# A change to a kernel

A Trainium2 kernel in raw Bass. Each change is traced through the code before it is run; then its result is given, and at the end why.

## The inputs

From the reference program:

~~~python
kernel_name = 'mk_decoder_postln_d1_seqx_r8_bbb4d6'
~~~

The reference program's inputs, by name, type and shape:

~~~text
x: float32 [16, 128, 128]
ctx_1024: float32 [16, 128, 128]
L0_attn_ln_gamma: float32 [128]
L0_attn_ln_beta: float32 [128]
L0_attn_w_qkv: float32 [128, 3072]
L0_attn_w_out: float32 [1024, 128]
L0_attn_b_out: float32 [128]
L0_ffn_gate_w: float32 [128, 8]
L0_ffn_gate_b: float32 [8]
L0_ffn_w1: float32 [8, 128, 512]
L0_ffn_b1: float32 [8, 512]
L0_ffn_w2: float32 [8, 512, 128]
L0_ffn_b2: float32 [8, 128]
L0_ffn_ln_g: float32 [128]
L0_ffn_ln_b: float32 [128]
~~~

## The kernel

This version passes the check below. Parts that the changes do not touch are left out, as marked.

~~~python
import math
from contextlib import ExitStack
import concourse.bass as bass
from concourse import mybir
F32 = mybir.dt.float32
F32R = mybir.dt.float32r
U32 = mybir.dt.uint32
I32 = mybir.dt.int32
ALU = mybir.AluOpType
ACT = mybir.ActivationFunctionType
AX = mybir.AxisListType
B, N, D = 16, 128, 128
H, HD = 16, 64
PAIRS = H // 2
QUADS = H // 4
E, F = 8, 512
FT = F // 128
CHUNK = 512
EPS = 1e-5
INV_TEMP = 1.0 / 0.9
CROSS_SCALE = float(D) ** -0.5
CHUNKS = [0, 2 * CHUNK, CHUNK, 3 * CHUNK, 4 * CHUNK, 5 * CHUNK]
# ... lines 23 to 31 stand in the diff
ALL_TILES = sum(TILES)
STRIDE = [2048, 1024]
ROWS = [E * S for S in STRIDE]
TAKEN = ALL_TILES * SLOTS
W = D + E
FULL = [T // SLOTS for T in TOKENS]
SCATTERED = [32 * (n1 - n0) for n0, n1 in ROUTED]
# ... lines 39 to 46 stand in the diff
def made(count, most):
    return min(count, most)
# ... lines 49 to 51 left out
    def has(self, k):
        return 0 <= self.b + k < B
# ... lines 54 to 58 left out
def after(eng, sem, count):
    if count > 0:
        eng.wait_ge(sem, count)
def decoder_kernel(nc, x, ctx_kv, ln_gamma, ln_beta, w_qkv, w_out, b_out, gate_w, gate_b,
                   w1, b1, w2, b2, ffn_g, ffn_b, rope, masks, route, out):
    with ExitStack() as stack:
        def sb(name, shape, dt=F32):
            return stack.enter_context(nc.sbuf_tensor(name, shape, dt))
        def sem(name):
            return stack.enter_context(nc.semaphore(name))
        x_slots = [nc.dram_tensor(f"x_slots_{g}", (ROWS[g], W), F32, kind="Internal").ap() for g in range(2)]
        y_tokens = nc.dram_tensor("y_tokens", (TAKEN + 2 * B * N, D), F32, kind="Internal").ap()
# ... lines 71 to 88 left out
        iota8 = routes[:, 0:E]
# ... lines 90 to 102 left out
        ffng_bc = sb("ffng_bc", [128, D])
# ... lines 104 to 106 left out
        half = sb("half", [128, 1])
        euler = sb("euler", [128, 1])
# ... lines 109 to 115 left out
        x_all = sb("x_all", [128, B, W])
# ... lines 117 to 140 left out
        y2 = sb("y2", [128, D])
        x2T = sb("x2T", [128, 2, N])
# ... lines 143 to 149 stand in the diff
        carried = sb("carried", [128, E])
        row_e = sb("row_e", [128, 8, E])
        row_p = sb("row_p", [128, 2, 8, E])
        row_f = sb("row_f", [128, 2, 8])
        rows = sb("rows", [128, 2, B], U32)
# ... lines 155 to 164 left out
        expert_of = [sb(f"expert_of_{g}", [1, TILES[g]], I32) for g in range(2)]
        row_of = [sb(f"row_of_{g}", [1, TILES[g]], I32) for g in range(2)]
# ... lines 167 to 169 left out
        g_sb = sb("g_sb", [128, 2, FT, SLOTS])
# ... lines 171 to 177 stand in the diff
                self.stats = sb(name + "_stats", [128, tiles, 6])
                self.mv = sb(name + "_mv", [128, tiles, 2])
                self.veps = sb(name + "_veps", [128, tiles])
                self.rstd = sb(name + "_rstd", [128, tiles])
                self.s_stats = sem(name + "_stats_made")
                self.s_mv = sem(name + "_moments_made")
# ... lines 184 to 208 stand in the diff
        s_bout = sem("b_out_loaded")
# ... lines 210 to 237 left out
        s_cdots = sem("cross_dots_masked")
# ... lines 239 to 255 left out
        s_biased = sem("x_biased")
# ... lines 257 to 268 stand in the diff
        s_rsteps = [sem(f"row_{c}_steps_done") for c in range(len(ROUTED))]
        s_rows = sem("rows_made")
        s_tsteps = [sem(f"tile_list_{g}_steps_done") for g in range(2)]
        s_tiles = sem("tile_list_made")
        s_scattered = [sem(f"x2_scattered_{c}") for c in range(len(ROUTED))]
# ... lines 274 to 282 left out
        s_paired = [sem(f"pairs_loaded_{k}") for k in range(len(SETS))]
        s_gated = sem("first_expert_gated")
        s_mixed = sem("experts_mixed")
# ... lines 286 to 292 stand in the diff
            return v.rearrange("(a n) -> a n", a=1).to_broadcast([128, v.shape[0]])
        def group_of(u):
            g = 0 if u < TILES[0] else 1
            return g, u - FIRST[g]
        @block.sync
        def _(sp):
            x_t = x.rearrange("b p d -> p b d")
            sp.dma_start(x_all[:, 0:2, 0:D], x_t[:, 0:2, :]).then_inc(s_x[0], 16)
            for c, col in enumerate(CHUNKS):
                sp.dma_start(wqkv_in[c], w_qkv[:, col:col + CHUNK]).then_inc(s_wqkv[c], 16)
# ... lines 303 to 313 left out
            def clear(g, lo, per):
                dst = x_slots[g][lo:lo + 128 * per].rearrange("(p r) d -> p (r d)", p=128)
# ... lines 316 to 340 left out
            def load(u):
# ... lines 342 to 347 left out
                sp.dma_start(x_in[:, n, :], x_slots[g][bass.ds(row, SLOTS), :]).then_inc(s_x_in[n], 16)
                after(sp, s_h, 2 * (u - W_RING) + 2)
                sp.dma_start(w1_in[:, u % W_RING, :], w1.rearrange("e d f -> (e d) f")[bass.ds(e * D, D), :]
                             ).then_inc(s_w1_in[u % W_RING], 16)
            def scattered(tiles):
                for n in range(Y_RING):
                    sp.wait_ge(s_y_out[n], 16 * len(range(n, tiles, Y_RING)))
            def pair(k):
                n0, n1 = SETS[k]
                src = y_tokens[TAKEN + 2 * N * n0:TAKEN + 2 * N * n1].rearrange("(n p j) d -> p n (j d)", p=N, j=2)
# ... lines 358 to 364 stand in the diff
                sp.wait_ge(s_scattered[c], SCATTERED[c])
            for u in range(LEAD):
                load(u)
# ... lines 368 to 388 stand in the diff
            for dst, src in [(ident[:, :], masks[0]), (vec_rows[0:1, :], ln_gamma.rearrange("(a n) -> a n", a=1)),
                             (vec_rows[1:2, :], ln_beta.rearrange("(a n) -> a n", a=1)),
                             (vec_rows[2:2 + E * FT, :], b1.rearrange("e (f p) -> (e f) p", p=128))]:
                act.dma_start(dst, src).then_inc(s_first, 16)
            def wqkv_high(c):
                act.wait_ge(s_wqkv[c], 16)
                act.activation(wqkv_hi[:, c, :], wqkv_in[c], ACT.Copy).then_inc(s_wqkv_hi, 1)
# ... lines 396 to 401 left out
            def gelu(u, which, e):
                act.wait_ge(s_h, 2 * u + which + 1)
                for j in range(2):
                    f = 2 * which + j
                    ins = act.activation(g_sb[:, u % 2, f, :], h_ps[which][:, j * SLOTS:(j + 1) * SLOTS], ACT.Gelu,
# ... lines 407 to 447 left out
            def iteration(t):
# ... lines 449 to 459 left out
                if t.has(2):
                    after(act, s_proj, 6 * (b + 1))
                    for xn in (xn_f, xn_hi):
                        act.activation(xn[:, t.ring(2), :], turn_ps[:, 2 * N:3 * N], ACT.Identity, bias=beta,
                                       scale=gamma).then_inc(s_xn, 1)
# ... lines 465 to 494 left out
                if t.has(-2):
                    act.wait_ge(s_cprobsT, b - 1)
                    act.activation(cprobsT[:, :], turn_ps[:, 0:N], ACT.Copy).then_inc(s_cprobsT_sb, 1)
                if t.has(1):
                    after(act, s_pv, 2 * b)
                    for j in range(2):
                        act.wait_ge(s_proj, 6 * (b + 1) + 5 + j)
                        act.activation(v_sb[:, t.ring(1), j * CHUNK:(j + 1) * CHUNK], proj_ps[j],
# ... lines 503 to 510 stand in the diff
            def wqkv_low(c):
# ... lines 512 to 520 stand in the diff
                g = GROUP_OF[c]
                pool.wait_ge(s_rows, c + 1)
                pool.wait_ge(s_cleared[g], CLEARED)
                pool.indirect_dma_start(out=x_slots[g], out_offset=bass.IndirectOffsetOnAxis(ap=rows[:, j, n:n + 1], axis=0),
                                        in_=x_all[:, n, :], in_offset=None).then_inc(s_scattered[c], 16)
            def rotate(b, c):
                pool.wait_ge(s_roped, 4 * b + c + 1)
                after(pool, s_rotT, 4 * b + c - 1)
# ... lines 529 to 532 left out
                pool.tensor_tensor(o[:, :, 1, :], co[:, :, 1, :], si[:, :, 0, :], ALU.add).then_inc(s_rot, 1)
            def normalise(b, t):
                pool.wait_ge(s_rden, 4 * b + t + 1)
                pool.tensor_tensor(probs[:, t, :, :], probs[:, t, :, :],
                                   rden[:, t, :].unsqueeze(2).to_broadcast([128, 4, N]),
                                   ALU.mult).then_inc(s_probs, 1)
            def shift(c):
                n0, n1 = ROUTED[c]
# ... lines 541 to 546 stand in the diff
                pool.indirect_dma_start(out=y_tokens, out_offset=bass.IndirectOffsetOnAxis(ap=y_to[:, n, :], axis=0),
                                        in_=y_out[:, n, :], in_offset=None).then_inc(s_y_out[n], 16)
# ... lines 549 to 560 stand in the diff
                b = t.b
                if t.has(-1):
                    normalise(b - 1, 3)
                if t.has(-3):
                    norm_2.root(pool, b - 2)
# ... lines 566 to 595 left out
                if t.has(2):
# ... lines 597 to 599 left out
                    pool.tensor_tensor(x_all[:, b + 2, 0:D], x_all[:, b + 2, 0:D], bout_bc[:, :], ALU.add).then_inc(s_biased, 1)
                drain(b, 3)
# ... lines 602 to 624 stand in the diff
            for buf in sums:
                dve.memset(buf[:, 0:PAD, :], 0.0)
            def rope_products(b, c):
                dve.wait_ge(s_proj, 6 * b + c + 1)
                after(dve, s_rot, 4 * b + c - 1)
                p = proj_ps[c % 2].rearrange("p (h j) -> p h j", j=HD)
                for kind, dst in ((COS, rope_cos), (SIN, rope_sin)):
                    table = ropes[:, c % 2, kind, :].unsqueeze(1).to_broadcast([128, CHUNK // HD, HD])
                    ins = dve.tensor_tensor(dst[:, c % 2, :].rearrange("p (h j) -> p h j", j=HD), p, table, ALU.mult)
                ins.then_inc(s_roped, 1)
# ... lines 635 to 638 left out
            def recip(b, t):
                dve.wait_ge(s_exp, 4 * b + t + 1)
                dve.reciprocal(rden[:, t, :], den[:, t, :]).then_inc(s_rden, 1)
# ... lines 642 to 645 left out
            def normed(norm, n, dst, src):
                dve.wait_ge(norm.s_rstd, n)
                return dve.tensor_scalar(dst, src, norm.mv[:, 0, 0:1], norm.rstd[:, 0:1], ALU.subtract, ALU.mult)
# ... lines 649 to 695 stand in the diff
                dve.wait_ge(s_rank, c + 1)
                if COUNTED[c]:
# ... lines 698 to 715 stand in the diff
                dve.wait_ge(s_tsteps[g], 2)
                dve.tensor_reduce(tiles_of[:, :], filled[:, :, 0:K], AX.X, ALU.add).then_inc(s_tsteps[g], 1)
                dve.wait_ge(s_tsteps[g], 3)
                dve.tensor_tensor(ends_p[:, :, :], upto, tiles_of[:, :].unsqueeze(1).to_broadcast([1, E, E]),
# ... lines 720 to 725 stand in the diff
                dve.wait_ge(s_tsteps[g], 6)
                dve.tensor_reduce(tile_e[:, 0:T], past[:, 0:T, :], AX.X, ALU.add)
                dve.tensor_tensor(past_p[:, 0:T, :], past[:, 0:T, :], tiles_of[:, :].unsqueeze(1).to_broadcast([1, T, E]),
                                  ALU.mult).then_inc(s_tsteps[g], 1)
# ... lines 730 to 735 stand in the diff
                dve.wait_ge(s_tsteps[g], 9)
                dve.scalar_tensor_tensor(tile_s[:, 0:T], tile_e[:, 0:T], float(STRIDE[g]), tile_r[:, 0:T], ALU.mult,
# ... lines 738 to 752 stand in the diff
                if t == 0:
# ... lines 754 to 756 left out
                after(dve, s_y_out[n], 16 * (u // Y_RING))
# ... lines 758 to 781 stand in the diff
                dve.wait_ge(s_wqkv_hi, c + 1)
                dve.tensor_tensor(wqkv_lo[:, c, :], wqkv_in[c], wqkv_hi[:, c, :],
                                  ALU.subtract).then_inc(s_wqkv_lo[0], 1)
            def iteration(t):
# ... lines 786 to 792 left out
                if t.has(-3):
                    dve.wait_ge(s_cross, b - 2)
                    dve.wait_ge(s_crden, b - 2)
                    dve.scalar_tensor_tensor(y2[:, :], small_ps, cden[:, 1:2], x1[:, t.ring(-3), :], ALU.mult,
                                             ALU.add).then_inc(s_y2, 1)
                    dve.wait_ge(s_y2, b - 2)
                    norm_2.moments(dve, [y2[:, :]])
# ... lines 800 to 804 left out
                if t.has(0):
# ... lines 806 to 813 stand in the diff
                    recip(b, 1)
                if t.has(-2):
                    dve.wait_ge(s_dots, b - 1)
                    dve.tensor_tensor(cdots[:, :], small_ps, cmask[:, :], ALU.add).then_inc(s_cdots, 1)
                    dve.wait_ge(s_cdots, b - 1)
                    dve.tensor_reduce(cneg[:, 0:1], cdots[:, :], AX.X, ALU.max, negate=True).then_inc(s_cmax, 1)
                    dve.wait_ge(s_cmax, b - 1)
                    dve.tensor_scalar(cneg[:, 1:2], cneg[:, 0:1], CROSS_SCALE, None, ALU.mult).then_inc(s_cneg, 1)
                drain(b, 1)
                if t.has(0):
# ... lines 824 to 831 stand in the diff
                    dve.wait_ge(s_x[0 if b + 3 < 2 else 1], 16)
                    norm_x.moments(dve, [x_all[:, b + 3, 0:D]])
# ... lines 834 to 837 left out
                if t.has(-1):
                    dve.wait_ge(s_attn, b)
                    dve.wait_ge(s_biased, b)
                    dve.tensor_tensor(y1[:, :], small_ps, x_all[:, b - 1, 0:D], ALU.add).then_inc(s_y1, 1)
                    dve.wait_ge(s_y1, b)
                    norm_1.moments(dve, [y1[:, :]])
# ... lines 844 to 851 stand in the diff
                if t.has(-1):
                    normed(norm_1, b, x1[:, t.ring(-1), :], y1[:, :]).then_inc(s_x1, 1)
                if t.has(-2):
                    dve.wait_ge(s_cexp, b - 1)
                    dve.reciprocal(cden[:, 1:2], cden[:, 0:1]).then_inc(s_crden, 1)
# ... lines 857 to 868 left out
                    dve.wait_ge(s_const, CONSTS)
# ... lines 870 to 942 stand in the diff
            pe.transpose(probsT_ps[:, 0:2 + E * FT], vec_rows[:, :], ident[0:2 + E * FT, 0:2 + E * FT]).then_inc(s_vecT, 1)
            def project(b, r, c):
                if c == 0:
                    pe.wait_ge(s_xn_lo, b + 1)
                if c < 2:
                    after(pe, s_v, 2 * b + c - 1)
                else:
                    pe.wait_ge(s_roped, 4 * b + c - 1)
                if b == 0:
                    engine = 0 if c in VECTOR_LOWS else 1
                    pe.wait_ge(s_wqkv_lo[engine], (VECTOR_LOWS, POOL_LOWS)[engine].index(c) + 1)
# ... lines 954 to 960 left out
            def transpose_rot(b, c):
# ... lines 962 to 971 left out
                for p in range(4):
                    ins = pe.transpose(turn_ps[:, p * N:(p + 1) * N], rot[:, c % 2, p * 128:(p + 1) * 128], ident[:, :])
                ins.then_inc(s_rotT, 1)
            def turn_three(t):
# ... lines 976 to 979 left out
                if t.has(-2):
# ... lines 981 to 983 left out
                    ins = pe.transpose(turn_ps[:, N:2 * N], ctx_in[:, t.ring(-2), :], ident[:, :])
                if t.has(2):
                    pe.wait_ge(s_xc, b + 3)
                    ins = pe.transpose(turn_ps[:, 2 * N:3 * N], xc[:, t.ring(2), :], ident[:, :])
                ins.then_inc(s_turned, 1)
            def scores(b, r, t):
                pe.wait_ge(s_rotT_sb, 4 * b + (2 if t < 2 else 4))
                after(pe, s_exp, 4 * b + t - 1)
                for j in range(4):
                    pair, side = head_of(t, j)
                    rows_ = slice(HD * side, HD * side + HD)
                    ins = pe.matmul(score_ps[t % 2][:, j * N:(j + 1) * N], rotT[rows_, r, 0, pair, :],
                                    rotT[rows_, r, 1, pair, :], start=True, stop=True)
                ins.then_inc(s_scores, 1)
            def transpose_probs(b, t):
                pe.wait_ge(s_probs, 4 * b + t + 1)
                after(pe, s_probsT_sb, 4 * b + t)
                for j in range(4):
                    ins = pe.transpose(probsT_ps[:, j * N:(j + 1) * N], probs[:, t, j, :], ident[:, :])
                ins.then_inc(s_probsT, 1)
            def values(b, r, o):
# ... lines 1005 to 1007 left out
                for j in range(8):
                    quad = 2 * o + j % 2
                    pair, side = head_of(quad, j // 2)
                    h = 2 * pair + side
                    ins = pe.matmul(pv_ps[HD * side:HD * side + HD, (j // 2) * N:(j // 2 + 1) * N],
# ... lines 1013 to 1022 left out
            def ranks(c):
                n0, n1 = ROUTED[c]
                k = n1 - n0
                at, count, steps = SUMS[c]
                summed = sums[steps % 2]
                pe.wait_ge(s_summed, c + 1)
                before = summed[:, at - 1:at - 1 + k, :].rearrange("p n e -> p (n e)")
                for j in range(2):
                    chosen = hot[:, j, n0:n1, :].rearrange("p n e -> p (n e)")
                    pe.matmul(rank_ps[:, 0:k * E], earlier[:, :], chosen, start=(j == 0), stop=False)
                ins = pe.matmul(rank_ps[:, 0:k * E], ones[:, :], before, start=False, stop=True)
                if COUNTED[c]:
                    ins = pe.matmul(count_ps, ones[:, :], summed[:, PAD + count - 1, :], start=True, stop=True)
                ins.then_inc(s_rank, 1)
# ... lines 1037 to 1052 left out
            def expert_out(u, which, e):
# ... lines 1054 to 1058 left out
                for j in range(2):
                    f = 2 * which + j
                    ins = pe.matmul(oe_ps[u % 2], g_sb[:, u % 2, f, :], w2_sb[:, bass.ds(e * F + f * D, D)],
# ... lines 1062 to 1091 left out
            def iteration(t):
# ... lines 1093 to 1136 left out
                if t.has(-1):
                    pe.wait_ge(s_heads, 2 * b)
# ... lines 1139 to 1150 stand in the diff
                    turned_copied(b)
                    pe.transpose(turn_ps[:, 0:N], x_all[:, b - 3, 0:D], ident[:, :]).then_inc(s_x2T, 1)
# ... lines 1153 to 1160 left out
                if t.has(-2):
                    pe.wait_ge(s_cexp, b - 1)
                    after(pe, s_rotT_sb, made(4 * (b + 1) + 2, 4 * B))
                    after(pe, s_x2T_sb, b - 2)
# ... lines 1165 to 1167 left out
                drain(b, 3)
            turns(iteration)
# ... lines 1170 to 1196 stand in the diff
def shape_constants():
# ... lines 1198 to 1231 left out
~~~

## The check

Each version is built for the chip and then run in the instruction-level simulator with its race detector on. The run must end, and the outputs must be finite and agree with the reference within bounds. A version can fail by a data race, a semaphore race, a deadlock, NaN or inf, wrong values, a read of memory that it has not written, or a refusal by the build. The simulator fills memory that was never written with NaN and refuses most reads of bytes that still belong to an earlier tile. The race detector takes semaphore waits and drains, with what follows from them, as order. Queue order serves between TensorE's matmuls and transposes, except in the row-tile case below; on another engine it does not order a compute instruction's write after an earlier compute instruction's read, whatever the distance. It also counts as data races, when nothing orders them, two engines on one PSUM bank and 32-partition quadrant, reads included; two matmuls from different row tiles of one tiling mode into one bank and quadrant; and two Pool instructions in which different Q7 cores both read or both write the same 16 partitions, the cores being counted from each operand's start partition. A wait on an engine's compute instruction covers its earlier compute instructions. Most reads of SBUF or PSUM bytes last written under another tensor's name are refused, padding included.

## Change 1, to the kernel above

~~~diff
--- before.py
+++ after.py
@@ -23,9 +23,10 @@
 ROPE_CHUNKS = 4
 COS, SIN = 0, 1
 SLOTS = 128
-GROUPS = [(0, 11), (11, B)]
-ROUTED = [(0, 5), (5, 8), (8, 11), (11, B)]
-GROUP_OF = [0, 0, 0, 1]
+GROUPS = [(0, 10), (10, B)]
+ROUTED = [(0, 5), (5, 8), (8, 10), (10, 13), (13, B)]
+GROUP_OF = [0, 0, 0, 1, 1]
+LAST_PART = [2, 4]
 TOKENS = [N * (n1 - n0) for n0, n1 in GROUPS]
 TILES = [(2 * T - E) // SLOTS + E for T in TOKENS]
 FIRST = [0, TILES[0]]
@@ -39,8 +40,10 @@
 RING, LEAD = 8, 4
 W_RING = 6
 Y_RING = 6
-SETS = [(0, 4), (4, 8), (8, 11), (11, 14), (14, B)]
-WIDE = 4
+WIDE = 2
+SETS = [(n, n + WIDE) for n in range(0, B, WIDE)]
+FIRST_SETS = GROUPS[0][1] // WIDE
+Z_RING = 3
 PAD = 8
 def head_of(t, j):
     return 4 * (t // 2) + j, t % 2
@@ -143,7 +146,6 @@
         logits = sb("logits", [128, B, E])
         top = sb("top", [128, B, 8])
         top_at = sb("top_at", [128, B, 8], U32)
-        top_atf = sb("top_atf", [128, 2, B])
         pair_g = sb("pair_g", [128, 4, B])
         hot = sb("hot", [128, 2, B, E])
         sums = [sb(f"sums_{n}", [128, 2 * PAD, E]) for n in range(2)]
@@ -171,7 +173,7 @@
         y_out = sb("y_out", [128, Y_RING, D])
         y_to = sb("y_to", [128, Y_RING, 1], U32)
         y_pair = sb("y_pair", [128, B, 2, D])
-        z, z1, z2 = (sb(name, [128, 2, WIDE, D]) for name in ("z", "z1", "z2"))
+        z, z1, z2 = (sb(name, [128, Z_RING, WIDE, D]) for name in ("z", "z1", "z2"))
         res = sb("res", [128, B, D])
         class Norm:
             def __init__(self, name, tiles=1):
@@ -184,25 +186,24 @@
                 self.s_veps = sem(name + "_veps_made")
                 self.s_rstd = sem(name + "_rstd_made")
                 self.tiles_done = 0
-            def moments(self, dve, tiles):
+            def moments(self, dve, tiles, at=0):
                 k = len(tiles)
                 self.tiles_done += k
                 for t, tile in enumerate(tiles):
-                    dve.bn_stats(self.stats[:, t, :], tile).then_inc(self.s_stats, 1)
+                    dve.bn_stats(self.stats[:, at + t, :], tile).then_inc(self.s_stats, 1)
                 dve.wait_ge(self.s_stats, self.tiles_done)
                 dve.memset(hold[:, :], 0.0)
                 for t in range(k):
-                    dve.bn_aggr(self.mv[:, t, :], self.stats[:, t, :]).then_inc(self.s_mv, 1)
+                    dve.bn_aggr(self.mv[:, at + t, :], self.stats[:, at + t, :]).then_inc(self.s_mv, 1)
                 dve.wait_ge(self.s_mv, self.tiles_done)
-                dve.tensor_scalar(self.veps[:, 0:k], self.mv[:, 0:k, 1], EPS, None,
+                dve.tensor_scalar(self.veps[:, at:at + k], self.mv[:, at:at + k, 1], EPS, None,
                                   ALU.add).then_inc(self.s_veps, 1)
-            def root(self, pool, n, k=1):
+            def root(self, pool, n, k=1, at=0):
                 pool.wait_ge(self.s_veps, n)
-                pool.tensor_tensor(self.rstd[:, 0:k], self.veps[:, 0:k], half[:, :].to_broadcast([128, k]),
+                pool.tensor_tensor(self.rstd[:, at:at + k], self.veps[:, at:at + k], half[:, :].to_broadcast([128, k]),
                                    ALU.pow).then_inc(self.s_rstd, 1)
         norm_x, norm_1, norm_2 = Norm("norm_x"), Norm("norm_1"), Norm("norm_2")
-        norm_f, norm_3 = Norm("norm_f", WIDE), Norm("norm_3", WIDE)
-        last_f, last_3 = Norm("last_f", WIDE), Norm("last_3", WIDE)
+        norm_f, norm_3 = Norm("norm_f", Z_RING * WIDE), Norm("norm_3", Z_RING * WIDE)
         s_x = [sem("x_first_loaded"), sem("x_rest_loaded")]
         s_first = sem("ident_and_vectors_loaded")
         s_rope = sem("rope_tables_loaded")
@@ -257,12 +258,11 @@
         s_xn_lo = sem("xn_lo_made")
         s_logits = sem("logits_made")
         s_logits_sb = sem("logits_copied")
-        s_scaled = sem("logits_scaled")
         s_top = sem("largest_found")
         s_where = sem("largest_experts_found")
         s_diff = sem("logit_difference_made")
         s_gexp = sem("gate_exp_made")
-        s_gsteps = [sem(f"gating_{c}_steps_done") for c in range(len(ROUTED))]
+        s_gsteps = [sem(f"gating_{g}_steps_done") for g in range(2)]
         s_choice = [sem(f"choice_{c}_steps_done") for c in range(len(ROUTED))]
         s_summed = sem("earlier_batches_summed")
         s_rank = sem("ranks_made")
@@ -286,7 +286,8 @@
         s_shifted = sem("residual_shifted")
         s_z = sem("ffn_scaled")
         s_y3 = sem("ffn_residual_added")
-        s_res = sem("final_normalised")
+        s_res = sem("final_normalised_by_VectorE")
+        s_res_pool = sem("final_normalised_by_GpSimd")
         s_out = sem("out_stored")
         block = stack.enter_context(nc.Block())
         def bcast(v):
@@ -358,7 +359,10 @@
                 sp.dma_start(y_pair[:, n0:n1, :, :].rearrange("p n j d -> p n (j d)"), src).then_inc(s_paired[k], 16)
             def store(k):
                 n0, n1 = SETS[k]
-                sp.wait_ge(s_res, k + 1)
+                if k < FIRST_SETS:
+                    sp.wait_ge(s_res, k + 1)
+                else:
+                    sp.wait_ge(s_res_pool, k - FIRST_SETS + 1)
                 sp.dma_start(out[n0:n1].rearrange("b p d -> p b d"), res[:, n0:n1, :]).then_inc(s_out, 16)
             sp.wait_ge(s_tiles, 1)
             for c in range(3):
@@ -368,21 +372,20 @@
             for u in range(LEAD, ALL_TILES):
                 if u == FIRST[1]:
                     sp.wait_ge(s_tiles, 2)
-                    sp.wait_ge(s_scattered[3], SCATTERED[3])
+                    for c in (3, 4):
+                        sp.wait_ge(s_scattered[c], SCATTERED[c])
                 load(u)
-                if u == FIRST[1] + LEAD + 1:
+                if u == PAIRS_AFTER:
                     scattered(TILES[0])
-                    pair(0)
-                    pair(1)
-                    pair(2)
-            store(0)
-            store(1)
-            store(2)
+                if PAIRS_AFTER <= u < PAIRS_AFTER + FIRST_SETS:
+                    pair(u - PAIRS_AFTER)
+            for k in range(FIRST_SETS - 1):
+                store(k)
             scattered(ALL_TILES)
-            pair(3)
-            pair(4)
-            store(3)
-            store(4)
+            for k in range(FIRST_SETS, len(SETS)):
+                pair(k)
+            for k in range(FIRST_SETS - 1, len(SETS)):
+                store(k)
             sp.wait_ge(s_out, 16 * len(SETS))
         @block.scalar
         def _(act):
@@ -503,8 +506,22 @@
                                        ACT.Copy).then_inc(s_v, 1)
                 drain(b, 3)
             turns(iteration)
+            def gate_first(k):
+                n0, n1 = SETS[k]
+                act.wait_ge(s_gsteps[0 if k < FIRST_SETS else 1], 3)
+                act.wait_ge(s_paired[k], 16)
+                after(act, s_z, k - Z_RING + 1)
+                for n in range(n0, n1):
+                    ins = act.activation(z[:, k % Z_RING, n - n0, :], y_pair[:, n, 0, :], ACT.Copy,
+                                         scale=pair_g[:, 2, n:n + 1])
+                ins.then_inc(s_gated, 1)
             for u in range(EARLY_TILES, ALL_TILES):
                 tile(u)
+                for k in MIX_AT:
+                    if u == MIX_AT[k]:
+                        gate_first(k)
+            for k in range(FIRST_SETS, len(SETS)):
+                gate_first(k)
         @block.gpsimd
         def _(pool):
             pool.wait_ge(s_half, 1)
@@ -512,9 +529,9 @@
                 pool.wait_ge(s_wqkv_hi, c + 1)
                 pool.tensor_tensor(wqkv_lo[:, c, :], wqkv_in[c], wqkv_hi[:, c, :],
                                    ALU.subtract).then_inc(s_wqkv_lo[1], 1)
-            def gate_exp(c):
-                pool.wait_ge(s_diff, c + 1)
-                n0, n1 = ROUTED[c]
+            def gate_exp(g):
+                pool.wait_ge(s_diff, g + 1)
+                n0, n1 = GROUPS[g]
                 pool.tensor_tensor(pair_g[:, 1, n0:n1], euler[:, :].to_broadcast([128, n1 - n0]), pair_g[:, 0, n0:n1],
                                    ALU.pow).then_inc(s_gexp, 1)
             def scatter(c, n, j):
@@ -541,6 +558,13 @@
                 pool.wait_ge(s_scattered[c], SCATTERED[c])
                 pool.tensor_tensor(x_all[:, n0:n1, 0:D], x_all[:, n0:n1, 0:D],
                                    ffnb_bc[:, :].unsqueeze(1).to_broadcast([128, n1 - n0, D]), ALU.add).then_inc(s_shifted, 1)
+            def last_norm(k):
+                n0, n1 = SETS[k]
+                at = k % Z_RING * WIDE
+                for i in range(n1 - n0):
+                    ins = pool.tensor_scalar(res[:, n0 + i, :], z2[:, k % Z_RING, i, :], norm_3.mv[:, at + i, 0:1],
+                                             norm_3.rstd[:, at + i:at + i + 1], ALU.subtract, ALU.mult)
+                ins.then_inc(s_res_pool, 1)
             def send(u):
                 n = u % Y_RING
                 pool.wait_ge(s_y, u + 1)
@@ -549,12 +573,11 @@
             def drain(b, slot):
                 for c, n, j in SCATTER_AT.get((b, slot), []):
                     scatter(c, n, j)
-                if (b, slot) in ((9, 3), (12, 3)):
-                    gate_exp(RANKED.index(b))
                 if (b, slot) == (B, 0):
-                    gate_exp(2)
                     for c in range(3):
                         shift(c)
+                if (b, slot) == (B, 2):
+                    gate_exp(0)
                 for u in EARLY.get((b, slot), []):
                     send(u)
             def iteration(t):
@@ -602,23 +625,32 @@
             turns(iteration)
             for u in range(EARLY_TILES, ALL_TILES):
                 send(u)
-                if u == LATE + 2:
-                    gate_exp(3)
-                if LATE + 4 <= u < LATE + 4 + 2 * (B - ROUTED[3][0]):
-                    i = u - LATE - 4
-                    scatter(3, ROUTED[3][0] + i // 2, i % 2)
+                if LATE + 3 <= u < LATE + 3 + B - ROUTED[4][0]:
+                    n = ROUTED[4][0] + u - LATE - 3
+                    scatter(4, n, 0)
+                    scatter(4, n, 1)
+                if u == LATE + 6:
+                    gate_exp(1)
                 if u == SHIFT_AT:
                     shift(3)
-                for k in range(3):
+                if u == SHIFT_AT + 2:
+                    shift(4)
+                for k in MIX_AT:
                     if u == MIX_AT[k] + 1:
-                        norm_f.root(pool, k + 1, SETS[k][1] - SETS[k][0])
+                        norm_f.root(pool, k + 1, WIDE, k % Z_RING * WIDE)
                     if u == MIX_AT[k] + 2:
-                        norm_3.root(pool, k + 1, SETS[k][1] - SETS[k][0])
-            for norm in (norm_f, last_f, norm_3, last_3):
-                norm.root(pool, 4 if norm in (norm_f, norm_3) else 1, SETS[3][1] - SETS[3][0] if norm in (norm_f, norm_3) else SETS[4][1] - SETS[4][0])
+                        norm_3.root(pool, k + 1, WIDE, k % Z_RING * WIDE)
+            k = FIRST_SETS - 1
+            norm_f.root(pool, k + 1, WIDE, k % Z_RING * WIDE)
+            norm_3.root(pool, k + 1, WIDE, k % Z_RING * WIDE)
+            for k in range(FIRST_SETS, len(SETS)):
+                norm_f.root(pool, k + 1, WIDE, k % Z_RING * WIDE)
+            for k in range(FIRST_SETS, len(SETS)):
+                norm_3.root(pool, k + 1, WIDE, k % Z_RING * WIDE)
+                last_norm(k)
         @block.vector
         def _(dve):
-            dve.memset(euler[:, :], math.e)
+            dve.memset(euler[:, :], math.exp(INV_TEMP))
             dve.memset(half[:, :], -0.5).then_inc(s_half, 1)
             dve.memset(zeros[:, :], 0.0).then_inc(s_zeros, 1)
             dve.memset(ones[:, :], 1.0)
@@ -649,47 +681,42 @@
             def logits_copy(n):
                 dve.wait_ge(s_logits, n + 1)
                 dve.tensor_tensor(logits[:, n, :], logits_ps, gateb_bc[:, :], ALU.add).then_inc(s_logits_sb, 1)
-            def scale_logits(n):
+            def find_largest(n):
                 dve.wait_ge(s_logits_sb, n + 1)
-                dve.tensor_scalar(logits[:, n, :], logits[:, n, :], INV_TEMP, None, ALU.mult).then_inc(s_scaled, 1)
-            def find_largest(n):
-                dve.wait_ge(s_scaled, n + 1)
                 dve.max(top[:, n, :], logits[:, n, :]).then_inc(s_top, 1)
             def find_experts(n):
                 dve.wait_ge(s_top, n + 1)
                 dve.max_index(top_at[:, n, :], top[:, n, :], logits[:, n, :]).then_inc(s_where, 1)
-            def choose(c):
+            def mark_experts(c):
+                n0, n1 = ROUTED[c]
+                full = [128, 2, n1 - n0, E]
+                dve.wait_ge(s_where, n1)
+                dve.tensor_tensor(hot[:, :, n0:n1, :], iota8.unsqueeze(1).unsqueeze(1).to_broadcast(full),
+                                  top_at[:, n0:n1, 0:2].rearrange("p n j -> p j n").unsqueeze(3).to_broadcast(full),
+                                  ALU.is_equal).then_inc(s_choice[c], 1)
+            def add_marks(c):
                 n0, n1 = ROUTED[c]
                 k = n1 - n0
-                dve.wait_ge(s_where, n1)
-                dve.tensor_tensor(pair_g[:, 0, n0:n1], top[:, n0:n1, 1], top[:, n0:n1, 0], ALU.subtract).then_inc(s_diff, 1)
-                dve.tensor_copy(top_atf[:, :, n0:n1], top_at[:, n0:n1, 0:2].rearrange("p n j -> p j n")).then_inc(s_choice[c], 1)
+                at, count, steps = SUMS[c]
                 dve.wait_ge(s_choice[c], 1)
-                full = [128, 2, k, E]
-                dve.tensor_tensor(hot[:, :, n0:n1, :], iota8.unsqueeze(1).unsqueeze(1).to_broadcast(full),
-                                  top_atf[:, :, n0:n1].unsqueeze(3).to_broadcast(full), ALU.is_equal).then_inc(s_choice[c], 1)
-                dve.wait_ge(s_choice[c], 2)
                 dve.tensor_tensor(x_all[:, n0:n1, D:W], hot[:, 1, n0:n1, :],
                                   token_row[:, n0:n1].unsqueeze(2).to_broadcast([128, k, E]), ALU.add)
-                at, count, steps = SUMS[c]
                 if at > PAD:
-                    dve.wait_ge(s_choice[c - 1], 3 + SUMS[c - 1][2])
+                    dve.wait_ge(s_choice[c - 1], 2 + SUMS[c - 1][2])
                     dve.tensor_copy(sums[0][:, PAD, :], carried[:, :])
                 dve.tensor_tensor(sums[0][:, at:at + k, :], hot[:, 0, n0:n1, :], hot[:, 1, n0:n1, :],
                                   ALU.add).then_inc(s_choice[c], 1)
-                dve.wait_ge(s_choice[c], 3)
-                for s in range(steps):
-                    src, dst = sums[s % 2], sums[(s + 1) % 2]
-                    lo, hi, back = PAD, PAD + count, 1 << s
-                    ins = dve.tensor_tensor(dst[:, lo:hi, :], src[:, lo:hi, :], src[:, lo - back:hi - back, :], ALU.add)
-                    if s < steps - 1:
-                        ins.then_inc(s_choice[c], 1)
-                        dve.wait_ge(s_choice[c], 4 + s)
-                    else:
-                        ins.then_inc(s_summed, 1)
-                if not COUNTED[c]:
-                    dve.wait_ge(s_summed, c + 1)
-                    dve.tensor_copy(carried[:, :], sums[steps % 2][:, PAD + count - 1, :]).then_inc(s_choice[c], 1)
+            def sum_step(c, step):
+                at, count, steps = SUMS[c]
+                src, dst = sums[step % 2], sums[(step + 1) % 2]
+                lo, hi, back = PAD, PAD + count, 1 << step
+                dve.wait_ge(s_choice[c], 2 + step)
+                ins = dve.tensor_tensor(dst[:, lo:hi, :], src[:, lo:hi, :], src[:, lo - back:hi - back, :], ALU.add)
+                ins.then_inc(s_choice[c] if step < steps - 1 else s_summed, 1)
+            def carry_sum(c):
+                at, count, steps = SUMS[c]
+                dve.wait_ge(s_summed, c + 1)
+                dve.tensor_copy(carried[:, :], sums[steps % 2][:, PAD + count - 1, :]).then_inc(s_choice[c], 1)
             def take_ranks(c):
                 n0, n1 = ROUTED[c]
                 k = n1 - n0
@@ -698,18 +725,20 @@
                     dve.tensor_copy(counts[:, :], count_ps[0:1, :]).then_inc(s_tsteps[GROUP_OF[c]], 1)
                 dve.tensor_tensor(row_e[:, 0:k, :], rank_ps[:, 0:k * E].rearrange("p (n e) -> p n e", e=E),
                                   first_row[GROUP_OF[c]].unsqueeze(1).to_broadcast([128, k, E]), ALU.add).then_inc(s_rsteps[c], 1)
-            def make_rows(c):
+            def pick_rows(c):
                 n0, n1 = ROUTED[c]
                 k = n1 - n0
                 dve.wait_ge(s_rsteps[c], 1)
                 dve.tensor_tensor(row_p[:, :, 0:k, :], hot[:, :, n0:n1, :],
                                   row_e[:, 0:k, :].unsqueeze(1).to_broadcast([128, 2, k, E]), ALU.mult).then_inc(s_rsteps[c], 1)
+            def make_rows(c):
+                n0, n1 = ROUTED[c]
                 dve.wait_ge(s_rsteps[c], 2)
-                dve.tensor_reduce(row_f[:, :, 0:k], row_p[:, :, 0:k, :], AX.X, ALU.add).then_inc(s_rsteps[c], 1)
+                dve.tensor_reduce(row_f[:, :, 0:n1 - n0], row_p[:, :, 0:n1 - n0, :], AX.X, ALU.add).then_inc(s_rsteps[c], 1)
                 dve.wait_ge(s_rsteps[c], 3)
-                dve.tensor_copy(rows[:, :, n0:n1], row_f[:, :, 0:k]).then_inc(s_rows, 1)
-            def list_tiles(g):
-                T, K = TILES[g], FULL[g]
+                dve.tensor_copy(rows[:, :, n0:n1], row_f[:, :, 0:n1 - n0]).then_inc(s_rows, 1)
+            def count_tiles(g):
+                K = FULL[g]
                 dve.wait_ge(s_tsteps[g], 1)
                 dve.tensor_tensor(filled[:, :, 0:K], counts[:, :].unsqueeze(2).to_broadcast([1, E, K]),
                                   fills[:, 0:K].unsqueeze(1).to_broadcast([1, E, K]), ALU.is_gt).then_inc(s_tsteps[g], 1)
@@ -720,6 +749,8 @@
                                   ALU.mult).then_inc(s_tsteps[g], 1)
                 dve.wait_ge(s_tsteps[g], 4)
                 dve.tensor_reduce(ends[:, :], ends_p[:, :, :], AX.X, ALU.add).then_inc(s_tsteps[g], 1)
+            def place_tiles(g):
+                T = TILES[g]
                 dve.wait_ge(s_tsteps[g], 5)
                 dve.tensor_tensor(past[:, 0:T, :], tile_no[:, 0:T].unsqueeze(2).to_broadcast([1, T, E]),
                                   ends[:, :].unsqueeze(1).to_broadcast([1, T, E]), ALU.is_ge).then_inc(s_tsteps[g], 1)
@@ -730,6 +761,8 @@
                 dve.wait_ge(s_tsteps[g], 7)
                 dve.tensor_reduce(tile_s[:, 0:T], past_p[:, 0:T, :], AX.X, ALU.add).then_inc(s_tsteps[g], 1)
                 dve.tensor_scalar(expert_of[g][:, :], tile_e[:, 0:T], float(E - 1), None, ALU.min)
+            def list_tiles(g):
+                T = TILES[g]
                 dve.wait_ge(s_tsteps[g], 8)
                 dve.scalar_tensor_tensor(tile_r[:, 0:T], tile_s[:, 0:T], -float(SLOTS), tile_row[:, 0:T], ALU.mult,
                                          ALU.add).then_inc(s_tsteps[g], 1)
@@ -738,15 +771,19 @@
                                          ALU.add).then_inc(s_tsteps[g], 1)
                 dve.wait_ge(s_tsteps[g], 10)
                 dve.tensor_scalar(row_of[g][:, :], tile_s[:, 0:T], float(ROWS[g] - SLOTS), None, ALU.min).then_inc(s_tiles, 1)
-            def gate_pair(c):
-                n0, n1 = ROUTED[c]
-                dve.wait_ge(s_gexp, c + 1)
+            def gate_difference(g):
+                n0, n1 = GROUPS[g]
+                dve.wait_ge(s_top, n1)
+                dve.tensor_tensor(pair_g[:, 0, n0:n1], top[:, n0:n1, 1], top[:, n0:n1, 0], ALU.subtract).then_inc(s_diff, 1)
+            def gate_pair(g):
+                n0, n1 = GROUPS[g]
+                dve.wait_ge(s_gexp, g + 1)
                 d, e, g0, g1 = (pair_g[:, j, n0:n1] for j in range(4))
-                dve.tensor_scalar(d, e, 1.0, None, ALU.add).then_inc(s_gsteps[c], 1)
-                dve.wait_ge(s_gsteps[c], 1)
-                dve.reciprocal(g0, d).then_inc(s_gsteps[c], 1)
-                dve.wait_ge(s_gsteps[c], 2)
-                dve.tensor_tensor(g1, e, g0, ALU.mult).then_inc(s_gsteps[c], 1)
+                dve.tensor_scalar(d, e, 1.0, None, ALU.add).then_inc(s_gsteps[g], 1)
+                dve.wait_ge(s_gsteps[g], 1)
+                dve.reciprocal(g0, d).then_inc(s_gsteps[g], 1)
+                dve.wait_ge(s_gsteps[g], 2)
+                dve.tensor_tensor(g1, e, g0, ALU.mult).then_inc(s_gsteps[g], 1)
             def tile(u):
                 g, t = group_of(u)
                 n = u % Y_RING
@@ -758,24 +795,33 @@
                 dve.tensor_tensor(y_to[:, n, :], x_in[:, u % RING, bass.ds(e + D, 1)], taken_row[:, u:u + 1], ALU.max)
                 dve.tensor_tensor(y_out[:, n, :], oe_ps[u % 2], b2_bc[:, bass.ds(e * D, D)], ALU.add).then_inc(s_y, 1)
             def drain(b, slot):
-                if (b, slot) in ((9, 0), (12, 0)):
-                    choose(RANKED.index(b))
-                if (b, slot) == (14, 0):
-                    scale_logits(10)
-                    find_largest(10)
-                    find_experts(10)
-                if (b, slot) == (14, 1):
-                    choose(2)
-                if b in RANKED and slot == 2:
-                    take_ranks(RANKED.index(b))
-                if b in RANKED and slot == 3:
-                    make_rows(RANKED.index(b))
-                if (b, slot) in ((10, 1), (13, 1)):
-                    gate_pair((b - 10) // 3)
+                for c, first in enumerate(CHOSEN):
+                    if (b, slot) == (first, 2):
+                        mark_experts(c)
+                    if (b, slot) == (first, 3):
+                        add_marks(c)
+                    if (b, slot) == (first + 1, 0):
+                        sum_step(c, 0)
+                    if (b, slot) == (first + 1, 1):
+                        for step in range(1, SUMS[c][2]):
+                            sum_step(c, step)
+                    if (b, slot) == (first + 1, 2):
+                        if not COUNTED[c]:
+                            carry_sum(c)
+                        take_ranks(c)
+                    if (b, slot) == (first + 1, 3):
+                        pick_rows(c)
+                        if c == LAST_PART[0]:
+                            count_tiles(0)
+                        make_rows(c)
                 if (b, slot) == (15, 0):
+                    place_tiles(0)
+                if (b, slot) == (15, 1):
                     list_tiles(0)
-                if (b, slot) == (16, 3):
-                    gate_pair(2)
+                if (b, slot) == (B, 1):
+                    gate_difference(0)
+                if (b, slot) == (B + 1, 0):
+                    gate_pair(0)
                 for u in EARLY.get((b, slot), []):
                     tile(u)
             def wqkv_low(c):
@@ -806,8 +852,8 @@
                     row_max(b, 1)
                 if t.has(-3):
                     normed(norm_2, b - 2, x_all[:, b - 3, 0:D], y2[:, :]).then_inc(s_x2, 1)
-                if t.has(-4) and b != 14:
-                    scale_logits(b - 4)
+                if t.has(-4):
+                    find_largest(b - 4)
                 if t.has(1):
                     rope_products(b + 1, 1)
                 if t.has(0):
@@ -824,8 +870,8 @@
                     row_max(b, 2)
                 if t.has(-1):
                     heads_copy(b - 1, t.ring(-1), 1)
-                if t.has(-4) and b != 14:
-                    find_largest(b - 4)
+                if t.has(-4):
+                    find_experts(b - 4)
                 if t.has(1):
                     rope_products(b + 1, 2)
                 if t.has(3):
@@ -844,8 +890,6 @@
                 drain(b, 2)
                 if t.has(0):
                     row_max(b, 3)
-                if t.has(-4) and b != 14:
-                    find_experts(b - 4)
                 if t.has(3):
                     after(dve, s_turned, b + 2)
                     normed(norm_x, b + 4, xc[:, t.ring(3), :], x_all[:, b + 3, 0:D]).then_inc(s_xc, 1)
@@ -870,73 +914,85 @@
             turns(iteration)
             def mix(k):
                 n0, n1 = SETS[k]
-                dve.wait_ge(s_paired[k], 16)
-                for n in range(n0, n1):
-                    ins = dve.tensor_scalar(z[:, k % 2, n - n0, :], y_pair[:, n, 0, :], pair_g[:, 2, n:n + 1], None, ALU.mult)
-                ins.then_inc(s_gated, 1)
                 dve.wait_ge(s_gated, k + 1)
                 for n in range(n0, n1):
-                    ins = dve.scalar_tensor_tensor(z[:, k % 2, n - n0, :], y_pair[:, n, 1, :], pair_g[:, 3, n:n + 1], z[:, k % 2, n - n0, :],
-                                                   ALU.mult, ALU.add)
+                    cell = z[:, k % Z_RING, n - n0, :]
+                    ins = dve.scalar_tensor_tensor(cell, y_pair[:, n, 1, :], pair_g[:, 3, n:n + 1], cell, ALU.mult, ALU.add)
                 ins.then_inc(s_mixed, 1)
-            def centre(k, norm):
+            def centre(k):
+                at = k % Z_RING * WIDE
+                dve.wait_ge(s_mixed, k + 1)
+                norm_f.moments(dve, [z[:, k % Z_RING, i, :] for i in range(WIDE)], at)
+                for i in range(WIDE):
+                    ins = dve.scalar_tensor_tensor(z1[:, k % Z_RING, i, :], z[:, k % Z_RING, i, :],
+                                                   norm_f.mv[:, at + i, 0:1], ffng_bc[:, :], ALU.subtract, ALU.mult)
+                ins.then_inc(s_z, 1)
+            def add_residual(k):
                 n0, n1 = SETS[k]
-                dve.wait_ge(s_mixed, k + 1)
-                norm.moments(dve, [z[:, k % 2, i, :] for i in range(n1 - n0)])
-                for i in range(n1 - n0):
-                    ins = dve.scalar_tensor_tensor(z1[:, k % 2, i, :], z[:, k % 2, i, :], norm.mv[:, i, 0:1], ffng_bc[:, :],
-                                                   ALU.subtract, ALU.mult)
-                ins.then_inc(s_z, 1)
-            def add_residual(k, norm, m, norm2):
-                n0, n1 = SETS[k]
-                dve.wait_ge(norm.s_rstd, m)
-                dve.wait_ge(s_shifted, len(ROUTED))
+                at = k % Z_RING * WIDE
+                dve.wait_ge(norm_f.s_rstd, k + 1)
+                dve.wait_ge(s_shifted, 3 if k < FIRST_SETS else len(ROUTED))
                 dve.wait_ge(s_z, k + 1)
-                for i in range(n1 - n0):
-                    ins = dve.scalar_tensor_tensor(z2[:, k % 2, i, :], z1[:, k % 2, i, :], norm.rstd[:, i:i + 1], x_all[:, n0 + i, 0:D],
-                                                   ALU.mult, ALU.add)
+                if k - Z_RING >= FIRST_SETS:
+                    dve.wait_ge(s_res_pool, k - Z_RING - FIRST_SETS + 1)
+                for i in range(WIDE):
+                    ins = dve.scalar_tensor_tensor(z2[:, k % Z_RING, i, :], z1[:, k % Z_RING, i, :],
+                                                   norm_f.rstd[:, at + i:at + i + 1], x_all[:, n0 + i, 0:D], ALU.mult, ALU.add)
                 ins.then_inc(s_y3, 1)
                 dve.wait_ge(s_y3, k + 1)
-                norm2.moments(dve, [z2[:, k % 2, i, :] for i in range(n1 - n0)])
-            def last_norm(k, norm, m):
+                norm_3.moments(dve, [z2[:, k % Z_RING, i, :] for i in range(WIDE)], at)
+            def last_norm(k):
                 n0, n1 = SETS[k]
-                dve.wait_ge(norm.s_rstd, m)
-                for i in range(n1 - n0):
-                    ins = dve.tensor_scalar(res[:, n0 + i, :], z2[:, k % 2, i, :], norm.mv[:, i, 0:1], norm.rstd[:, i:i + 1],
-                                            ALU.subtract, ALU.mult)
+                at = k % Z_RING * WIDE
+                dve.wait_ge(norm_3.s_rstd, k + 1)
+                for i in range(WIDE):
+                    ins = dve.tensor_scalar(res[:, n0 + i, :], z2[:, k % Z_RING, i, :], norm_3.mv[:, at + i, 0:1],
+                                            norm_3.rstd[:, at + i:at + i + 1], ALU.subtract, ALU.mult)
                 ins.then_inc(s_res, 1)
             for u in range(EARLY_TILES, ALL_TILES):
                 tile(u)
                 if u == LATE:
                     logits_copy(B - 1)
-                    scale_logits(B - 1)
                     find_largest(B - 1)
+                    find_experts(B - 1)
                 if u == LATE + 1:
-                    find_experts(B - 1)
-                    choose(3)
+                    mark_experts(4)
+                    add_marks(4)
+                    for step in range(SUMS[4][2]):
+                        sum_step(4, step)
+                if u == LATE + 2:
+                    take_ranks(4)
+                    pick_rows(4)
+                    make_rows(4)
                 if u == LATE + 3:
-                    take_ranks(3)
-                    make_rows(3)
+                    count_tiles(1)
                 if u == LATE + 4:
+                    place_tiles(1)
+                if u == LATE + 5:
                     list_tiles(1)
-                    gate_pair(3)
-                for k in range(3):
+                    gate_difference(1)
+                if u == LATE + 8:
+                    gate_pair(1)
+                for k in MIX_AT:
+                    if u == MIX_AT[k] + 3:
+                        last_norm(k)
                     if u == MIX_AT[k]:
                         mix(k)
                     if u == MIX_AT[k] + 1:
-                        centre(k, norm_f)
+                        centre(k)
                     if u == MIX_AT[k] + 2:
-                        add_residual(k, norm_f, k + 1, norm_3)
-                    if u == MIX_AT[k] + 3:
-                        last_norm(k, norm_3, k + 1)
-            mix(3)
-            centre(3, norm_f)
-            mix(4)
-            centre(4, last_f)
-            add_residual(3, norm_f, 4, norm_3)
-            add_residual(4, last_f, 1, last_3)
-            last_norm(3, norm_3, 4)
-            last_norm(4, last_3, 1)
+                        add_residual(k)
+            k = FIRST_SETS - 1
+            mix(k)
+            centre(k)
+            add_residual(k)
+            last_norm(k)
+            for k in range(FIRST_SETS, len(SETS)):
+                mix(k)
+            for k in range(FIRST_SETS, len(SETS)):
+                centre(k)
+            for k in range(FIRST_SETS, len(SETS)):
+                add_residual(k)
         @block.tensor
         def _(pe):
             pe.wait_ge(s_first, 16 * 4)
@@ -1139,12 +1195,15 @@
                     after(pe, s_cdots, b - 1)
                     if b == 1:
                         pe.wait_ge(s_const, CONSTS)
-                    if b in RANKED:
+                    if b in RANKED[0:3]:
                         ranks(RANKED.index(b))
                     for p in range(PAIRS):
                         ins = pe.matmul(small_ps, headsT[:, t.ring(-1), p, :], wout[:, p, :], start=(p == 0),
                                         stop=(p == PAIRS - 1))
                     ins.then_inc(s_attn, 1)
+                if b == RANKED[3]:
+                    pe.wait_ge(s_cdots, B)
+                    ranks(3)
                 if t.has(-3):
                     pe.wait_ge(s_x2, b - 2)
                     after(pe, s_rotT_sb, made(4 * (b + 1) + 1, 4 * B))
@@ -1170,27 +1229,30 @@
             for u in range(EARLY_TILES, ALL_TILES):
                 tile(u)
                 if u == LATE + 2:
-                    ranks(3)
+                    ranks(4)
 VECTOR_LOWS, POOL_LOWS = [0, 2, 3], [1, 4, 5]
 CONSTS = 16 * 9
 CLEARED = 16 * (E + 1)
 ROUTE_COLS = 162 + B + ALL_TILES
-SUMS = [(PAD, 5, 3), (PAD + 1, 4, 2), (PAD + 1, 4, 2), (PAD, 5, 3)]
+SUMS = [(PAD, 5, 3), (PAD + 1, 4, 2), (PAD + 1, 3, 2), (PAD, 3, 2), (PAD + 1, 4, 2)]
 BEGIN = (B, 0)
 EARLY = {(B, 1): [0], (B, 2): [1, 2], (B, 3): [3], (B + 1, 0): [4], (B + 1, 1): [5], (B + 1, 2): [6], (B + 1, 3): [7],
          (B + 2, 0): [8], (B + 2, 1): [9], (B + 2, 2): [10], (B + 2, 3): [11]}
 EARLY_TILES = 12
 LATE = 12
+CHOSEN = [n1 + 3 for n0, n1 in ROUTED[0:4]]
+RANKED = [first + 1 for first in CHOSEN]
 SCATTER_AT = {(10, 0): [(0, 0, 0)], (10, 1): [(0, 0, 1)], (10, 2): [(0, 1, 0)], (10, 3): [(0, 1, 1)],
               (11, 0): [(0, 2, 0)], (11, 1): [(0, 2, 1)], (11, 2): [(0, 3, 0)], (11, 3): [(0, 3, 1)],
-              (12, 1): [(0, 4, 0)], (12, 2): [(0, 4, 1)],
+              (12, 0): [(0, 4, 0)], (12, 1): [(0, 4, 1)],
               (13, 0): [(1, 5, 0)], (13, 1): [(1, 5, 1)], (13, 2): [(1, 6, 0)], (13, 3): [(1, 6, 1)],
-              (14, 1): [(1, 7, 0)], (14, 2): [(1, 7, 1)],
-              (15, 0): [(2, 8, 0), (2, 8, 1)], (15, 1): [(2, 9, 0), (2, 9, 1)], (15, 2): [(2, 10, 0), (2, 10, 1)]}
-RANKED = [9, 12, 14]
-COUNTED = [False, False, True, True]
+              (14, 0): [(1, 7, 0)], (14, 1): [(1, 7, 1)],
+              (15, 0): [(2, 8, 0), (2, 8, 1)], (15, 1): [(2, 9, 0), (2, 9, 1)],
+              (17, 3): [(3, 10, 0), (3, 10, 1)], (18, 0): [(3, 11, 0), (3, 11, 1)], (18, 1): [(3, 12, 0), (3, 12, 1)]}
+COUNTED = [False, False, True, False, True]
 SHIFT_AT = 27
-MIX_AT = [33, 36, 40]
+PAIRS_AFTER = 37
+MIX_AT = {0: 33, 1: 36, 2: 39, 3: 42}
 _INS = ['x', 'ctx_1024', 'L0_attn_ln_gamma', 'L0_attn_ln_beta', 'L0_attn_w_qkv', 'L0_attn_w_out', 'L0_attn_b_out',
         'L0_ffn_gate_w', 'L0_ffn_gate_b', 'L0_ffn_w1', 'L0_ffn_b1', 'L0_ffn_w2', 'L0_ffn_b2', 'L0_ffn_ln_g',
         'L0_ffn_ln_b']
~~~

### Trace

1. The diff, hunk by hunk.
- Constants: GROUPS split at 10; ROUTED has five parts; WIDE=2, so SETS has 8 pairs, FIRST_SETS=10//2=5 and Z_RING=3.
- Buffers: `top_atf` removed; z, z1, z2 become [128,3,2,D]; norm_f and norm_3 take 6 tiles with an `at` offset.
- Semaphores: `s_scaled` removed, `s_gsteps` per group, `s_res_pool` added.
- Sync: `store`, the waits for scatters 3 and 4, and pairs issued from u=37.
- ScalarE: new `gate_first`, writing z and incrementing `s_gated`.
- GpSimd: `gate_exp` per group, `last_norm`, new scatter, shift and root schedule.
- VectorE: euler=exp(INV_TEMP), routing split into small steps, `mix` loses its first product, new tail.
- TensorE: ranks(3) at b=17, ranks(4) at u=14.
- Tables: SUMS, CHOSEN, RANKED, SCATTER_AT, COUNTED, MIX_AT.

2. Sizes. TOKENS=[1280,768]. TILES[0]=(2560-8)//128+8=27 and TILES[1]=(1536-8)//128+8=19, in all 46. An expert can hold at most 1280 rows of stride 2048, and 768 of stride 1024. Both fit. The z buffers go from 2·4 to 3·2 cells, so they shrink. `shape_constants` is mostly left out.

3. Gating arithmetic. With logits unscaled, the order is unchanged by a positive factor, and exp(1/0.9)^(l1-l0) equals the old e^((l1-l0)/0.9). `gate_difference(0)` waits `s_top` 10, which is reached at b=13. `gate_exp(0)` at (16,2) follows the difference at (16,1), and `gate_pair(0)` comes at (17,0). Group 1 has VectorE u=17, GpSimd u=18, VectorE u=20. No cycle.

4. Does `mark_experts` find its indices? CHOSEN=[8,11,13,16]. At b=8, `find_experts(4)` runs between drain 1 and drain 2, giving `s_where`=5=n1. At b=16 it gives 13. Reading U32 `top_at` directly is legal, since VectorE converts integer inputs to fp32 and values up to 7 are exact.

5. `s_choice` counts. Part 0: mark 1, add 2, step 0 gives 3, step 1 gives 4, step 2 goes to `s_summed`, carry gives 5. Part 1 waits 2+3=5. Parts 1 and 3 have two steps: 1, 2, 3, carry 4, and their successors wait 4. Part 2 has k=2 from PAD+1, count 3. Part 4 has k=3, count 4. `before` of part 3 starts at PAD-1, which was zeroed. Each `take_ranks(c)` (b=9, 12, 14, 17) precedes `add_marks(c+1)`, so the TensorE reads of sums are over before the refill.

6. Tile lists. `counts` gives 1; count_tiles waits 1 to 4 and leaves 5; place_tiles waits 5 to 7 and leaves 8; list_tiles waits 8, 9, 10. Closed.

7. Ranks(3) at b=17 waits `s_cdots` 16 and `s_summed` 4. VectorE makes the dots after its drain 0 and the sums in drain 1, so both arrive. The PSUM placement of `rank_ps`, and the waits of the later writes at b=17, are left out; nothing is concluded from them.

8. Scatters. Part 3 at (17,3) waits `s_rows` 4, which VectorE makes at (17,3) before its tile 7. Part 4 at u=15,16,17 covers n=13,14,15, and SCATTERED[4]=96 matches six DMAs. Shifts 0 to 2 give `s_shifted`=3, covering batches 0 to 9; shifts 3 and 4 give 5.

9. Early pairs. Sync issues pair(0) after load(37) and pair(4) after load(41). ScalarE stops at u=33 for pair(0). The printed ring wait of load(37) is `s_h`>=2·31+2=64, from tile 31, already needed before tile 33. For k=3 at u=42, `after(act, s_z, 1)` is met by centre(0) at 34. These calls progress.

10. Is `gate_first` called once for each of the 8 sets? MIX_AT has keys 0, 1, 2, 3. In the ScalarE loop these give sets 0 to 3. After it stands `for k in range(FIRST_SETS, len(SETS))`, which is 5, 6, 7. Set 4 has no call. VectorE, however, runs `k = FIRST_SETS - 1` and `mix(k)`, which is mix(4), then mix(5), mix(6), mix(7). `gate_first` is defined after `turns(iteration)`, and the remaining ScalarE code is printed, so no unseen line calls it for 4.

11. Following mix(4). It waits `s_gated`>=5. Sets 0 to 3 give 4; the fifth increment comes from gate_first(5). That call waits `s_gsteps[1]`, `s_paired[5]` and `s_z`>=3 (centre(2) gave it), so it goes ahead. mix(4) then reads `y_pair[:, 8:10, 1, :]`, written by the pair(4) DMA, whose completion increments only `s_paired[4]`. The old mix had its own `dve.wait_ge(s_paired[k], 16)`; the change removed it and left the wait inside gate_first(k). Nobody waits `s_paired[4]`.

12. Could `s_paired[5]` cover pair(4)? Both are DMAs issued by sync. The Trainium skill's page "DMA: Bandwidth & Descriptors" states that completion is not FIFO per issuing engine. `scattered(ALL_TILES)` waits other DMAs, issued by GpSimd. So the DMA write and the VectorE read are unordered on every schedule. In addition, z slot 4%3=1 still holds set 1's mixed values, so the values would be wrong too.

13. Does the run end? gate_first(6) needs `s_z`>=4 and gate_first(7) needs `s_z`>=5, both reachable. The total of `s_gated` is 4+3=7. mix(7) waits 8, which never comes. VectorE stops, then GpSimd's `norm_f.root(pool, 6, ...)`, then sync's stores. That hang is certain as well, but it lies after mix(4), centre(4) and the rest of set 4, as well as mix(5) and mix(6).

14. The GpSimd tail: res for sets 5 to 7 and the z2 guard `k - Z_RING >= FIRST_SETS` is never true for k up to 7. z2 slots of sets 2, 3 and 4 were last read by VectorE, whose later self-waits order the rewrite. No further fault.

15. Weighing. The missing gate_first(4) first shows as mix(4) reading `y_pair` cells whose loading DMA nothing orders, which the race detector should report. The hang at mix(7) would come later and is the main alternative, should the detector accept order between DMAs of one queue. The forecast is a data race.

Verdict before the run: it fails with a data race (chance of passing: 3 in 100).

### Result

The version deadlocked.

~~~text
DeadlockException: Deadlock detected!
simulate(): machine quiescent with 29 timeline(s) still parked — deadlock:
  core 0 I-1013: parked on SemWait { wait: SyncWait { sync_type: semaphore, id: 250, ant_name: Some("final_normalised_by_GpSimd"), wait_mode: sem_ge_imm, wait_value: Some(1), wait_reg: None }, receive_overhead_ns: 0 }
  core 0 I-11901: parked on SemWait { wait: SyncWait { sync_type: semaphore, id: 97, ant_name: Some("barrier_Pool_Activation_PE_DVE_SP_release"), wait_mode: sem_ge_imm, wait_value: Some(1), wait_reg: None }, receive_overhead_ns: 4 }
  core 0 I-11903: parked on SemWait { wait: SyncWait { sync_type: semaphore, id: 97, ant_name: Some("barrier_Pool_Activation_PE_DVE_SP_release"), wait_mode: sem_ge_imm, wait_value: Some(1), wait_reg: None }, receive_overhead_ns: 12 }
  core 0 I-4613: parked on SemWait { wait: SyncWait { sync_type: semaphore, id: 114, ant_name: Some("norm_f_veps_made"), wait_mode: sem_ge_imm, wait_value: Some(6), wait_reg: None }, receive_overhead_ns: 35 }
[cut]
~~~

## Trying a fix

Steps 10 and 13 found it: `s_gated` ends at 7, so `mix(7)` starves, leaving `norm_f_veps_made` short of 6 and `final_normalised_by_GpSimd` short of 1. ScalarE must serve set 4. Separately, GpSimd's `last_norm` lacks the `norm_3.s_rstd` wait that VectorE's has.

~~~diff
--- before.py
+++ after.py
@@ -521,5 +521,5 @@
                     if u == MIX_AT[k]:
                         gate_first(k)
-            for k in range(FIRST_SETS, len(SETS)):
+            for k in range(FIRST_SETS - 1, len(SETS)):
                 gate_first(k)
         @block.gpsimd
@@ -562,4 +562,5 @@
                 n0, n1 = SETS[k]
                 at = k % Z_RING * WIDE
+                pool.wait_ge(norm_3.s_rstd, k + 1)
                 for i in range(n1 - n0):
                     ins = pool.tensor_scalar(res[:, n0 + i, :], z2[:, k % Z_RING, i, :], norm_3.mv[:, at + i, 0:1],
~~~

`gate_first(4)` waits `s_paired[4]` and `s_z` 2, both reachable, and brings `s_gated` to 8; `mix(4)` then follows pair(4). `gate_first(7)` needs `s_z` 5 from `centre(4)`, which precedes `mix(7)`, so no cycle arises. The added wait is met by the `norm_3.root` just before it, whose count is k + 1. The remaining risk is a race that the deadlock hid. Chance of passing: 80 in 100.

The patched version passed the check.

The run confirms that all eight sets are now gated and that the program ends; it was not run on a chip. The first hunk cures the hang and also puts the wait on `s_paired[4]` before `mix(4)`. The first hunk was not run without GpSimd's added `s_rstd` wait, so the need for that wait is not proven. The move of the first product to ScalarE stays, and no printed line shows another place to mend.

## Why change 1 failed

The rule is from the code: a `wait_ge` above the total of all increments never ends. Before the change each `mix` made its own first product and its own `s_gated` increment, so no set could be mixed without being gated. A chip would hang as well, since VectorE would wait on the same count.

The trace in hindsight. Steps 10 and 13 hold and decide the case. The error is in step 15, which ranked the race of step 12 above a hang that step 13 had called certain. It assumed that the detector would report the `y_pair` access of `mix(4)` before the hang. The part of the message that is printed shows only the deadlock; whether the detector orders that access, or reports later, is not shown. Nothing waited on `s_paired[4]`, and the patched version does. Step 12's "unordered on every schedule" goes too far, though: by the skill page on DMA that it names, a completion increment lands only after the earlier writes of its DMA engine, and both loads have 128 partitions outermost, so the wait on `s_paired[5]` may have covered `pair(4)` on a chip. The stale values in z slot 1, which step 12 also names, were a fault on any schedule.

Step 14, "No further fault", overlooked GpSimd's own `last_norm`, which reads the `norm_3.rstd` that the same engine's `root` has just written, with no wait between. The failing run parked before reaching it, and the patched version has the wait, so the effect of leaving it out is not run. Both instructions cover the same 128 partitions, so each core reads what it wrote itself; the skill's warning for Pool concerns different cores, and harm on a chip is unclear.

To carry over. When a change moves one step of a per-set sequence to another engine, list the set numbers each engine's loops and tail cover and compare total increments with the largest wait. A schedule table with four keys followed by a range from five leaves one set out.
